# A change to a kernel

A Trainium2 kernel in raw Bass. Each change is traced through the code before it is run; then its result is given, and at the end why.

## The inputs

From the reference program:

~~~python
kernel_name = 'mk_recurrent_d1_jaxref_r4_863e00'
~~~

The reference program's inputs, by name, type and shape:

~~~text
L0_attn_src: float32 [4, 2048, 256]
L0_attn_Wq: float32 [256, 1024]
L0_attn_bq: float32 [1024]
L0_attn_Wk: float32 [256, 1024]
L0_attn_bk: float32 [1024]
L0_attn_Wv: float32 [256, 1024]
L0_attn_bv: float32 [1024]
L0_attn_Wo: float32 [1024, 256]
L0_attn_bo: float32 [256]
L0_attn_W1: float32 [256, 1024]
L0_attn_b1: float32 [1024]
L0_attn_W2: float32 [1024, 256]
L0_attn_b2: float32 [256]
L0_attn_g1: float32 [256]
L0_attn_be1: float32 [256]
L0_attn_g2: float32 [256]
L0_attn_be2: float32 [256]
L0_ffn_w_gate: float32 [704, 256]
L0_ffn_w_up: float32 [704, 256]
L0_ffn_w_down: float32 [256, 704]
~~~

## The kernel

This version passes the check below. Parts that the changes do not touch are left out, as marked.

~~~python
import numpy as np
import concourse.bass as bass
from concourse import mybir
from contextlib import ExitStack
F32 = mybir.dt.float32
F32R = mybir.dt.float32r
ALU = mybir.AluOpType
ACT = mybir.ActivationFunctionType
AX = mybir.AxisListType
NT = 64
NG = NT // 4
D = 256
NB = 4
TB = 16
GRID_LO = float(2 ** 22 + 8)
GRID_MUL = float(2 ** 22)
SHRINK = 1.0 + 3.0 * 2.0 ** -24
LN_EPS = 1e-5
DEN_EPS = 1e-6
HALF = 352
DN_TILE = 1
H_BLOCKS = ((0, 1), (2, 3, 4, 5))
CHUNKS = ((0, 4), (4, 8), (8, 11))
GU_ORDER = (((0, 1), "GU"), ((0, 0), "GU"), ((1, 0), "GU"), ((1, 1), "GU"), ((2, 1), "GU"), ((2, 0), "GU"), ((3, 0), "GU"), ((3, 1), "GU"))
GQ_LIST = [k for k, bank in GU_ORDER if bank == "QH"]
GU_LIST = [k for k, bank in GU_ORDER if bank == "GU"]
HU_ORDER = [k for k, _ in GU_ORDER]
SIGNALS = (
    "A_vT", "A_xT", "A_k", "A_G", "A_b1w", "A_wT", "A_kv", "A_M",
    "A_wsh", "A_wTh", "A_xTh", "A_Kh", "A_xh", "A_e", "A_qc", "A_gt0", "A_mh",
    "cv", "A_one", "A_wk0", "A_wk1", "A_wq", "A_vc", "A_b1c", "A_wsl", "A_wTl", "A_xTl", "A_K", "A_Kl1", "A_st", "A_xn", "A_qv", "A_qr", "A_bvm",
    "A_ks", "A_gt1", "A_kvc", "A_ml",
    "cp", "A_rs", "A_nm", "A_vt", "A_Kl0", "A_xl", "A_wv", "A_qi", "A_qp",
    "xqT", "q", "guG", "guQ", "hT", "dw", "dn", "zs", "at", "f", "h", "x1T",
    "qr", "qe", "th", "hqc", "xqc", "xqTh", "hTh", "zc", "zh", "gth", "x1Th", "ge", "geh", "xn", "lnan", "lnbn",
    "sel", "Q", "hu", "hh", "hmx", "hsc", "hrd", "xmx", "xsc", "xrd", "xqTl", "hTl", "zi", "zd", "zq", "zl", "gb",
    "x1Tl", "gel", "lna", "lnb", "fin",
    "hin", "hout", "xin", "xout", "lnap", "lnbp", "lnav", "lnbv", "lnbs", "us", "xab", "xnb", "vb2", "half", "fo", "lastp",
    "wraw", "wk0", "wk1", "bk", "wgr0", "wgr1", "wgr2", "wdr", "vec", "row", "wqr", "wv", "x0", "x1", "x2", "m0", "m1", "ksr", "ksl", "kst", "xb0", "xb1", "xs0", "xs1", "xtl", "mld", "out0", "out1",
)
class Waits:
    def __init__(self, e):
        self.e, self.seen = e, {}
    def wait_ge(self, sem, n):
        if n > self.seen.get(sem.name, 0):
            self.seen[sem.name] = n
            self.e.wait_ge(sem, n)
def f(ap):
    return ap.bitcast(F32)
def bcast(v, n):
    return v.unsqueeze(0).broadcast_to([128, n])
def mm3(e, outp, lh, ll, rh, rl, start, stop, check=False):
    e.matmul(outp, lh, rh, start=start, stop=False, skip_group_check=check)
    e.matmul(outp, lh, rl, start=False, stop=False, skip_group_check=check)
    return e.matmul(outp, ll, rh, start=False, stop=stop, skip_group_check=check)
def rows_of_16(n):
    return ((0, n - n % 16), (n - n % 16, n)) if n % 16 else ((0, n),)
def gate_up_rows(c):
    rows = []
    for t in range(*CHUNKS[c]):
        at = t * 128
        while at < t * 128 + 128:
            s, r = at // HALF, at % HALF
            n = min(t * 128 + 128 - at, HALF - r)
            row = (s // 2) * HALF + r
            last = rows[-1] if rows else None
            if n == 128 and last and last[3] == 128 and last[4] == s % 2 and last[5] + 128 * last[1] == row:
                rows[-1] = (last[0], last[1] + 1) + last[2:]
            else:
                rows.append((t, 1, at % 128, n, s % 2, row))
            at += n
    return rows
def build(nc, src, Wq, bq, Wk, bk, Wv, bv, Wo, bo, W1, b1, W2, b2, g1, be1, g2, be2,
          wg, wu, wd, out):
    src_t = src.rearrange("b (g t p) d -> (b g) p t d", p=128, t=4)
    out_t = out.rearrange("b (g t p) d -> (b g) p t d", p=128, t=4)
    m_dram = nc.dram_tensor("m_scratch", [NB, 2, 128, 8 * D], F32, kind="Internal").ap()
    xt_dram = nc.dram_tensor("xt_scratch", [NG, 2, 128, 1024], F32, kind="Internal").ap()
    kr_dram = nc.dram_tensor("kr_scratch", [NB, 1024], F32, kind="Internal").ap()
    ks_dram = nc.dram_tensor("ks_scratch", [NB, 128, 256], F32, kind="Internal").ap()
    ctx = ExitStack()
    with ctx:
        S = {n: ctx.enter_context(nc.semaphore("s_" + n)) for n in SIGNALS}
        def pb(name, cols):
            return ctx.enter_context(nc.psum_tensor(name, [128, cols], F32))
        QH, AC, GU = pb("QH", 1024), pb("AC", 1024), pb("GU", 1024)
        TT, DN = pb("TT", 512), pb("DN", 512)
        def sb(name, shape, dt=F32, scope=ctx):
            return scope.enter_context(nc.sbuf_tensor(name, shape, dt))
        sb("before_weights", [128, 24])
        wqh, wql = sb("wqh", [128, 2, 1024], F32R), sb("wql", [128, 2, 1024], F32R)
        w1h, w1l = sb("w1h", [128, 2, 1024], F32R), sb("w1l", [128, 2, 1024], F32R)
        w2h, w2l = sb("w2h", [128, 8, D], F32R), sb("w2l", [128, 8, D], F32R)
        wgh, wgl = sb("wgh", [128, 2, 1408], F32R), sb("wgl", [128, 2, 1408], F32R)
        wdh, wdl = sb("wdh", [128, 6, D], F32R), sb("wdl", [128, 5, D], F32R)
        sb("after_weights", [128, 8])
        V = ExitStack()
        am_w, sn_w, rs_w = ([sb(f"{n}{i}", [128, 88], F32, V) for i in range(3)] for n in ("am_w", "sn_w", "rs_w"))
        V.close()
        vec = {n: sb("v_" + n, [128, D]) for n in ("bo", "g1", "be1", "b2", "g2", "be2")}
        cols = sb("cols", [128, 12])
        g1c, be1c, b1c = cols[:, 0:2], cols[:, 2:4], cols[:, 4:12]
        ident = sb("ident", [128, 128])
        neg1 = sb("neg1", [128, 1])
        nhalf, eps4, neg4 = (sb(n, [128, 4]) for n in ("nhalf", "eps4", "neg4"))
        rstd, nmr = sb("rstd", [128, NT]), sb("nmr", [128, NT])
        C = ExitStack()
        rawc, vrows = sb("rawc", [128, 1408], F32, C), sb("vrows", [12, 128], F32, C)
        C.close()
        Xb0, XN = sb("xb0", [128, 4, D]), sb("XN", [128, 4, D])
        am_x, sn_x, rs_x = ([sb(f"{n}{i}", [128, 32]) for i in range(2)] for n in ("am_x", "sn_x", "rs_x"))
        A1 = ExitStack()
        raw = sb("raw", [128, 2816], F32, A1)
        wkh, wkl = sb("wkh", [128, 2, 1024], F32R, A1), sb("wkl", [128, 2, 1024], F32R, A1)
        Ex = sb("ex", [128, 1024], F32, A1)
        K_alt = sb("kah", [128, 1024], F32R, A1), sb("kal", [128, 1024], F32R, A1)
        X = [sb(f"xa{i}", [128, 4, D], F32, A1) for i in range(3)]
        U = [sb(f"u{i}", [128, 1024], F32, A1) for i in range(2)]
        Kh, Kl = sb("kh", [128, 1024], F32R, A1), sb("kl", [128, 1024], F32R, A1)
        xth = [sb(f"xth{i}", [128, 2, D], F32R, A1) for i in range(2)]
        xtl = [sb(f"xtl{i}", [128, 2, D], F32R, A1) for i in range(2)]
        xnh = [sb(f"xnh{i}", [128, D], F32R, A1) for i in range(2)]
        xnl = [sb(f"xnl{i}", [128, D], F32R, A1) for i in range(2)]
        mv = sb("mv", [128, NT, 2], F32, A1)
        bst = sb("bst", [128, 4, 6], F32, A1)
        vtm, nmA = sb("vtm", [128, 4], F32, A1), sb("nmA", [128, 4], F32, A1)
        A1.close()
        xnTh, xnTl = sb("xnTh", [128, 2, 512], F32R), sb("xnTl", [128, 2, 512], F32R)
        xa = sb("xa", [128, 512])
        dn_s, zhi = sb("dn_s", [128, 128]), sb("zhi", [128, 128], F32R)
        zd = sb("zd", [128, 512], F32R)
        sel, sel16, sg = sb("sel", [128, 8, 128], F32R), sb("sel16", [128, 16]), sb("sg", [128, 2])
        am_h = [sb(f"am_h{i}", [128, 44]) for i in range(2)]
        sn_h, rs_h = ([sb(f"{n}{i}", [128, 44]) for i in range(2)] for n in ("sn_h", "rs_h"))
        XC = sb("xc", [128, 512])
        HC = sb("hc", [128, 704])
        xqh, xql = sb("xqh", [128, 2, D], F32R), sb("xql", [128, 2, D], F32R)
        Q32 = sb("Q32", [128, 8, 512])
        EG = [sb(f"eg{i}", [128, 512]) for i in range(2)]
        HB = [sb(f"hb{i}", [128, 768]) for i in range(3)]
        bs, mvb = ({k: sb(n + k, [128, 4, w]) for k in ("lna", "lnb")} for n, w in (("bs", 6), ("mvb", 2)))
        vt, rsb = ({k: sb(n + k, [128, 4]) for k in ("lna", "lnb")} for n in ("vt", "rsb"))
        nm, nmb = sb("nm", [128, 4]), sb("nmb", [128, 4])
        ksB = sb("ksB", [128, 256])
        Mh, Ml = sb("Mh", [128, 8, D], F32R), sb("Ml", [128, 8, D], F32R)
        Xb = [Xb0, sb("xb1", [128, 4, D])]
        sb("main_rest", [128, 682])
        A2 = ExitStack()
        wv_s, wo_s = sb("wv_s", [128, 2, 1024], F32, A2), sb("wo_s", [128, 8, D], F32, A2)
        gt = sb("gt", [128, 2, 1024], F32, A2)
        wk_row, wv_row = gt[:, 0, :], gt[:, 1, :]
        wq_row = wk_row
        rawd = raw[:, 0:1408]
        ksum = sb("ksum", [128, 8], F32, A2)
        ksA = sb("ksA", [128, 256], F32, A2)
        kvt = sb("kvt", [128, 8, 128], F32, A2)
        mhl = [[sb(f"m{p}{i}", [128, 2 * D], F32R, A2) for p in "hl"] for i in range(4)]
        A2.close()
        x1 = [sb(f"x1{i}", [128, 4, D]) for i in range(2)]
        xTh, xTl = sb("xTh", [128, 2, 512], F32R), sb("xTl", [128, 2, 512], F32R)
        Gb = sb("Gb", [128, 4, D])
        RH = [sb(f"rh{i}", [128, 512], F32R) for i in range(4)]
        RL = [sb(f"rl{i}", [128, 512], F32R) for i in range(4)]
        hqh, hql = sb("hqh", [128, 6, 128], F32R), sb("hql", [128, 6, 128], F32R)
        rw3 = raw[:].rearrange("p (t k) -> p t k", k=D)
        rd3 = rawd.rearrange("p (t k) -> p t k", t=2)
        raw2 = raw[:, 0:2048]
        def k_buf(i):
            return (K_alt[0][:], K_alt[1][:]) if i % 2 else (Kh[:], Kl[:])
        def weight_turn(n):
            if n < 6:
                c, kt = n // 2, n % 2
                t0, t1 = CHUNKS[c]
                src_l = [rw3[:, t, kt * 128:(kt + 1) * 128] for t in range(t0, t1)]
                return src_l, 128, wgh[:, kt, t0 * 128:t1 * 128], wgl[:, kt, t0 * 128:t1 * 128]
            kt = n - 6
            return [rd3[:, t, min(kt * 128, 576):min(kt * 128, 576) + 128] for t in range(2)], 128, wdh[:, kt, :], wdl[:, kt, :] if kt < 5 else None
        def quant_w(k):
            if k == 3:
                return rawd, rawc[:], 88
            t0, t1 = CHUNKS[k]
            nb = (t1 - t0) * 16
            return raw[:, t0 * D:t1 * D], rawc[:, 0:nb * 16], nb
        def m_buf(b, r):
            return mhl[r][0][:], mhl[r][1][:]
        def kv_bank(b, hf):
            return AC[:, 0:512] if b == NB - 1 and hf else DN[:]
        def m_bank(b, r):
            return (DN[:], AC[:, 512:1024], AC[:, 0:512], DN[:])[r] if b == NB - 1 else DN[:]
        def blocks(v):
            return v.rearrange("p (n k) -> p n k", k=16)
        def spread(v, nb):
            return v.unsqueeze(2).broadcast_to([128, nb, 16])
        turn_at = {13: 0, 15: 1, 17: 2, 18: 3, 29: 4, 32: 5, 33: 6, 43: 7, 45: 8, 46: 9, 47: 10, 49: 11}
        quant_at = {9: 0, 11: 1, 18: 2, 27: 3}
        scale_at = {10: 0, 11: 1, 18: 2, 27: 3}
        c_at = {12: 0, 14: 1, 20: 2, 30: 3}
        up_at = {12: 0, 14: 1, 21: 2, 30: 3}
        down_at = {12: 0, 15: 1, 22: 2, 31: 3}
        in_at = {10: 0, 12: 1, 19: 2, 27: 3}
        out_at = {12: 0, 16: 1, 23: 2, 31: 3}
        rest_at = {3: 1, 6: 2, 8: 3}
        kv_at, m_at = {3: 0, 5: 1}, {6: 0, 7: 1, 9: 2, 10: 3}
        load_at = {0: 1, 4: 2, 6: 3}
        split_at = {3: 1, 6: 2, 7: 3}
        W_LATER = {1: (Wq, wqh, wql, 2), 2: (W1, w1h, w1l, 2), 3: (W2, w2h, w2l, 8)}
        WSL = (4, 6, 8, 10)
        WSH = (4, 6, 8, 9)
        def mst_done(k):
            b, r = k // 4, k % 4
            return S[f"m{r % 2}"], 32 * (2 * b + r // 2 + 1)
        def main_done(w):
            w.wait_ge(S["A_G"], 2 * NT)
            w.wait_ge(S["A_K"], 2 * NT)
            w.wait_ge(S["A_xl"], NT)
            w.wait_ge(S["xs0"], 32 * (NT // 4))
            w.wait_ge(S["xs1"], 32 * (NT // 4))
        def maps_done(w):
            w.wait_ge(S["A_M"], 4 * NB)
            w.wait_ge(S["A_ml"], 4 * NB)
            w.wait_ge(S["A_mh"], 4 * NB)
            w.wait_ge(S["A_ml"], 4 * NB)
            w.wait_ge(S["A_ks"], 4 * NB)
            w.wait_ge(S["kst"], 16 * NB)
            w.wait_ge(S["m0"], 32 * 2 * NB)
            w.wait_ge(S["m1"], 32 * 2 * NB)
        def raw_done(w):
            w.wait_ge(S["A_wT"], 12)
            w.wait_ge(S["A_qp"], 4)
        def bx_done(g):
            return S[f"xb{g % 2}"], 16 * (g // 2 + 1)
        def x_quant(pr):
            return XN[:, 2 * pr:2 * pr + 2, :].rearrange("p t d -> p (t d)")
        def turn_src(x, pr, kt, t):
            return x[:, 2 * pr + t, kt * 128:(kt + 1) * 128]
        def turn_dst(o, kt, t):
            return o[:, kt * 256 + t * 128:kt * 256 + (t + 1) * 128]
        def pair(o):
            return o.rearrange("p (k n) -> p k n", k=2)
        def h_part(v, hf):
            return v[:, H_BLOCKS[hf][0]:H_BLOCKS[hf][-1] + 1, :]
        def h_turned(hf):
            return TT[:, 0:len(H_BLOCKS[hf]) * 128].rearrange("p (k n) -> p k n", n=128)
        def gu_bank(i, hf):
            return QH if (i % 4, hf) in GQ_LIST else GU
        def gu_done(i, hf):
            g, key = i // 4, (i % 4, hf)
            if key in GQ_LIST:
                return S["guQ"], len(GQ_LIST) * g + GQ_LIST.index(key) + 1
            return S["guG"], len(GU_LIST) * g + GU_LIST.index(key) + 1
        def gu_first(g, n):
            return [len(v) * g + max([k + 1 for k, (t, _) in enumerate(v) if t < n] + [0]) for v in (GU_LIST, GQ_LIST)]
        def hh_done(i, hf):
            return 8 * (i // 4) + HU_ORDER.index((i % 4, hf)) + 1
        block = ctx.enter_context(nc.Block())
        @block.sync
        def _(e):
            w = Waits(e)
            def load_x(g):
                if g >= 3:
                    w.wait_ge(S["A_xn"], 4 * (g - 3) + 4)
                    w.wait_ge(S["A_xT"], 2 * (g - 3) + 2)
                    w.wait_ge(S["A_xh"], 4 * (g - 3) + 4)
                    w.wait_ge(S["A_xl"], 4 * (g - 3) + 4)
                e.dma_start(X[g % 3][:], src_t[g]).then_inc(S[f"x{g % 3}"], 16)
            def load_xb(g):
                if g >= 2:
                    w.wait_ge(S["fo"], g - 1)
                e.dma_start(Xb[g % 2][:], src_t[g]).then_inc(S[f"xb{g % 2}"], 16)
            def load_xn(g):
                w.wait_ge(S["q"], 8 * g)
                w.wait_ge(S["xs0"], 32 * (g + 1))
                w.wait_ge(S["xs1"], 32 * (g + 1))
                for part, v in enumerate((xnTh, xnTl)):
                    for r in range(2):
                        e.dma_start(f(v[:, :, r * 256:(r + 1) * 256]),
                                    xt_dram[g, part, :, r * 512:(r + 1) * 512].rearrange("p (k n) -> p k n", k=2)).then_inc(S["xtl"], 16)
            def load_m(b):
                if b:
                    w.wait_ge(S["at"], 8 * 4 * b)
                    w.wait_ge(S["dn"], 4 * b)
                e.dma_start(f(Mh[:].rearrange("p j d -> p (j d)")), m_dram[b, 0]).then_inc(S["mld"], 16)
                e.dma_start(f(Ml[:].rearrange("p j d -> p (j d)")), m_dram[b, 1]).then_inc(S["mld"], 16)
                e.dma_start(ksB[:], ks_dram[b]).then_inc(S["mld"], 16)
            def ks_row(b):
                w.wait_ge(S["A_gt1"], b + 1)
                e.dma_start(kr_dram[b:b + 1, :], gt[127:128, 1, :]).then_inc(S["ksr"], 16)
            def ks_cols(b):
                w.wait_ge(S["ksr"], 16 * (b + 1))
                w.wait_ge(S["A_ks"], 4 * b)
                e.dma_start(ksum[:], kr_dram[b].rearrange("(j p) -> p j", p=128), allow_slow_non_contiguous=True).then_inc(S["ksl"], 16)
            def ks_out(b):
                w.wait_ge(S["A_ks"], 4 * b + 4)
                e.dma_start(ks_dram[b], ksA[:]).then_inc(S["kst"], 16)
            def store(g):
                w.wait_ge(S["fo"], g + 1)
                e.dma_start(out_t[g], x1[g % 2][:]).then_inc(S[f"out{g % 2}"], 16)
            load_x(0)
            wk_src = Wk.rearrange("(t p) n -> p t n", p=128)
            wk_dst = raw2.rearrange("p (t n) -> p t n", t=2)
            for half in range(2):
                c = half * 512
                if half == 0:
                    e.dma_start(wk_row, bcast(Wk[D - 1], 1024)).then_inc(S["wk0"], 16)
                e.dma_start(wk_dst[:, 0, c:c + 512], wk_src[:, 0, c:c + 512]).then_inc(S[f"wk{half}"], 16)
                for p0, p1 in rows_of_16(127):
                    e.dma_start(wk_dst[p0:p1, 1, c:c + 512], wk_src[p0:p1, 1, c:c + 512]).then_inc(S[f"wk{half}"], 16)
                if half == 0:
                    e.dma_start(wk_dst[127:128, 1, :], bk.unsqueeze(0)).then_inc(S["bk"], 16)
            load_x(1)
            for i in range(NT + 2):
                if i % 4 == 2 and i // 4 + 2 < NG:
                    load_x(i // 4 + 2)
                if i in load_at:
                    n = load_at[i]
                    wt, _, _, t = W_LATER[n]
                    w.wait_ge(S["A_wsh"], WSH[n - 1])
                    w.wait_ge(S["A_wsl"], WSL[n - 1])
                    if n == 3:
                        w.wait_ge(S["A_b1w"], 1)
                    if n == 1:
                        w.wait_ge(S["A_wk0"], 2)
                        w.wait_ge(S["A_wk1"], 2)
                        wq_src, wq_dst = wt.rearrange("(t p) n -> p t n", p=128), raw2.rearrange("p (t n) -> p t n", t=2)
                        e.dma_start(wq_row, bcast(wt[D - 1], 1024)).then_inc(S["wqr"], 16)
                        e.dma_start(wq_dst[:, 0, :], wq_src[:, 0, :]).then_inc(S["wqr"], 16)
                        for p0, p1 in rows_of_16(127):
                            e.dma_start(wq_dst[p0:p1, 1, :], wq_src[p0:p1, 1, :]).then_inc(S["wqr"], 16)
                        e.dma_start(wq_dst[127:128, 1, :], bq.unsqueeze(0)).then_inc(S["wqr"], 16)
                    else:
                        e.dma_start(raw2.rearrange("p (t n) -> p t n", t=t),
                                    wt.rearrange("(t p) n -> p t n", p=128)).then_inc(S["wraw"], 16)
                if i == 0:
                    for v, r, n in ((g1, 0, 2), (be1, 2, 2), (b1, 4, 8)):
                        e.dma_start(vrows[r:r + n, :], v.rearrange("(t p) -> t p", p=128)).then_inc(S["vec"], 16)
                if i == 2:
                    e.dma_start(wv_row, bcast(Wv[D - 1], 1024)).then_inc(S["wv"], 16)
                    wv_src = Wv.rearrange("(t p) n -> p t n", p=128)
                    e.dma_start(wv_s[:, 0, :], wv_src[:, 0, :]).then_inc(S["wv"], 16)
                    for p0, p1 in rows_of_16(127):
                        e.dma_start(wv_s[p0:p1, 1, :], wv_src[p0:p1, 1, :]).then_inc(S["wv"], 16)
                    e.dma_start(wv_s[127:128, 1, :], bv.unsqueeze(0)).then_inc(S["wv"], 16)
                    e.dma_start(wo_s[:], Wo.rearrange("(j p) n -> p j n", p=128)).then_inc(S["wv"], 16)
                if i == 50:
                    raw_done(w)
                    load_xb(0)
                    load_xn(0)
# ... lines 348 to 409 left out
        def _(e):
            w = Waits(e)
            def turn_x(pr):
# ... lines 413 to 418 left out
                for kt in range(2):
                    for t in range(2):
                        last = e.transpose(TT[:, kt * 256 + t * 128:kt * 256 + (t + 1) * 128],
                                           X[g % 3][:, t0 + t, kt * 128:(kt + 1) * 128], ident[:])
                last.then_inc(S["A_xT"], 1)
            def k_half(i, half):
# ... lines 425 to 452 left out
            def turn_cols():
                w.wait_ge(S["vec"], 48)
                w.wait_ge(S["cp"], 2)
                e.transpose(DN[:, 0:12], vrows[:], ident[0:12, 0:12]).then_inc(S["A_vT"], 1)
            def be1_w1():
                w.wait_ge(S["wraw"], 16)
# ... lines 459 to 464 left out
            def turn_w(n):
# ... lines 466 to 471 left out
                for i, t in enumerate(tiles):
                    last = e.transpose(DN[0:rows, i * 128:(i + 1) * 128], t, ident[:])
                    if n == 11:
                        last = e.transpose(DN[0:64, i * 128:(i + 1) * 128], t[:, 64:128], ident[:])
                last.then_inc(S["A_wT"], 1)
            def kv_map(b, hf):
# ... lines 478 to 518 left out
            def turn_xq(g, pr):
# ... lines 520 to 525 left out
                for kt in range(2):
                    for t in range(2):
                        last = e.transpose(turn_dst(TT, kt, t), turn_src(x, 0, kt, t), ident[:])
                last.then_inc(S["xqT"], 1)
            def proj(j, wh, wl, xh, xl):
                for kt in range(2):
                    last = mm3(e, QH[:, (j % 2) * 512:(j % 2 + 1) * 512], wh[:, kt, j * 128:(j + 1) * 128],
                               wl[:, kt, j * 128:(j + 1) * 128], xh[:, kt, :], xl[:, kt, :], kt == 0, kt == 1)
                return last
# ... lines 535 to 566 left out
            def acc(j, wh, wl, tiles=range(4)):
                for t in tiles:
                    last = mm3(e, AC[:, t * D:(t + 1) * D], RH[j % 4][:, t * 128:(t + 1) * 128],
                               RL[j % 4][:, t * 128:(t + 1) * 128], wh[:, j, :], wl[:, j, :],
                               j == 0 and t % 2 == 0, j == 7, True)
                return last
# ... lines 573 to 603 left out
            def turn_x1(g, pr):
# ... lines 605 to 608 left out
                for kt in range(2):
                    for t in range(2):
                        last = e.transpose(turn_dst(o, kt, t), turn_src(x1[g % 2], pr, kt, t), ident[:])
                last.then_inc(S["x1T"], 1)
            def h_proj(g, j):
# ... lines 614 to 642 left out
            def turn_h(i, hf):
# ... lines 644 to 650 left out
                for n, k in enumerate(H_BLOCKS[hf]):
                    last = e.transpose(TT[:, n * 128:(n + 1) * 128], HB[i % 3][:, k * 128:(k + 1) * 128], ident[:])
                last.then_inc(S["hT"], 1)
            def down(i):
# ... lines 655 to 669 left out
            for _ in range(10):
                e.transpose(DN[:, 0:128], ident[:], ident[:])
            turn_x(0)
            for _ in range(18):
                e.transpose(DN[:, 0:128], ident[:], ident[:])
            k_half(0, 0)
            k_half(0, 1)
# ... lines 677 to 913 left out
        def _(e):
# ... lines 915 to 936 left out
            def wk_hi(half):
# ... lines 938 to 941 left out
                e.activation(wkh[:, 0, c:c + 512], rt[:, 0, c:c + 512], ACT.Copy).then_inc(S["A_wsh"], 1)
                e.activation(wkh[:, 1, c:c + 512], rt[:, 1, c:c + 512], ACT.Identity, bias=ident[:, 127:128]).then_inc(S["A_wsh"], 1)
            def x_hi(i):
                w.wait_ge(S["A_xn"], i + 1)
                w.wait_ge(S["A_one"], i // 4 + 1)
                if i >= 2:
                    w.wait_ge(S["A_G"], 2 * (i - 2) + 2)
                e.activation(xnh[i % 2][:], X[(i // 4) % 3][:, i % 4, :], ACT.Copy).then_inc(S["A_xh"], 1)
            def k_hi(i, half):
                c = half * 512
                w.wait_ge(S["A_K"], 2 * i + half + 1)
                if i >= 2:
                    w.wait_ge(S["A_G"], 2 * (i - 2) + half + 1)
                e.activation(k_buf(i)[0][:, c:c + 512], U[i % 2][:, c:c + 512], ACT.Copy).then_inc(S["A_Kh"], 1)
            def k_exp(i, half):
                c = half * 512
                w.wait_ge(S["A_k"], 2 * i + half + 1)
                w.wait_ge(S["cv"], 2)
                w.wait_ge(S["A_K"], 2 * (i - 1) + half + 1)
                e.activation(Ex[:, c:c + 512], QH[:, c:c + 512], ACT.Exp, bias=neg1[:, 0:1]).then_inc(S["A_e"], 1)
            def quant_abs(k):
                a, c, _ = quant_w(k)
                w.wait_ge(S["A_qi"], k + 1)
                w.wait_ge(S["A_vT"], 1)
                w.wait_ge(S["A_qr"], 2 * k)
                e.activation(c, a, ACT.Abs, scale=GRID_MUL).then_inc(S["A_qc"], 1)
            def wT_hi(n):
                tiles, rows, hi, _ = weight_turn(n)
                w.wait_ge(S["A_wT"], n + 1)
                e.activation(hi, DN[0:rows, 0:len(tiles) * 128], ACT.Copy).then_inc(S["A_wTh"], 1)
            def xT_hi(pr):
                w.wait_ge(S["A_xT"], pr + 1)
                if pr >= 2:
                    w.wait_ge(S["A_k"], 2 * (2 * pr - 2))
                    w.wait_ge(S[f"xs{pr % 2}"], 32 * (pr // 2))
                e.activation(xth[pr % 2][:], pair(TT[:]), ACT.Copy).then_inc(S["A_xTh"], 1)
# ... lines 978 to 984 left out
            def m_hi(b, r):
                k = 4 * b + r
                w.wait_ge(S["A_M"], k + 1)
                if b:
                    w.wait_ge(*mst_done(k - 4))
                e.activation(m_buf(b, r)[0], m_bank(b, r), ACT.Copy).then_inc(S["A_mh"], 1)
# ... lines 991 to 1004 left out
            def q_bank(j):
                return QH[:, (j % 2) * 512:(j % 2 + 1) * 512]
            def q_exp(g, j):
                w.wait_ge(S["q"], 8 * g + j + 1)
                w.wait_ge(S["Q"], 8 * g + j - 1)
                e.activation(EG[j % 2][:], q_bank(j), ACT.Relu).then_inc(S["qr"], 1)
                w.wait_ge(S["qr"], 8 * g + j + 1)
                e.activation(q_bank(j), q_bank(j), ACT.Exp).then_inc(S["qe"], 1)
            def ring_hi(j, src, sem):
                e.activation(RH[j % 4][:], src, ACT.Copy).then_inc(S[sem], 1)
# ... lines 1015 to 1021 left out
            def gelu(g, j):
                w.wait_ge(S["h"], 8 * g + j + 1)
                w.wait_ge(S["A_b1c"], 1)
                e.activation(q_bank(j), q_bank(j), ACT.Gelu, bias=b1c[:, j:j + 1]).then_inc(S["ge"], 1)
# ... lines 1026 to 1032 left out
            def h_hi(i, hf):
                w.wait_ge(S["hT"], 2 * i + hf + 1)
                w.wait_ge(S["dw"], i)
                e.activation(h_part(hqh, hf), h_turned(hf), ACT.Copy).then_inc(S["hTh"], 1)
# ... lines 1037 to 1046 left out
            def ln_norm(sem, g, t):
                x = x1[g % 2]
                w.wait_ge(S[sem + "p"], 2 * g + 2)
                e.activation(x[:, t, :], x[:, t, :], ACT.Identity, bias=nmb[:, t:t + 1], scale=rsb[sem][:, t:t + 1]).then_inc(S[sem + "n"], 1)
            def gate_tanh(i, hf):
                w.wait_ge(*gu_done(i, hf))
                w.wait_ge(S["hT"], 2 * (i - 2))
                e.activation(HB[i % 3][:, hf * HALF:(hf + 1) * HALF], gu_bank(i, hf)[:, 0:HALF], ACT.Tanh, scale=0.5).then_inc(S["th"], 1)
            def g_tanh(i):
                g = i // 4
                w.wait_ge(S["dw"], i + 1)
                w.wait_ge(S["us"], g)
                e.activation(Gb[:, i % 4, :], DN[:, 0:D], ACT.Tanh, scale=0.5).then_inc(S["gth"], 1)
            def h_abs(i):
                w.wait_ge(S["hin"], i + 1)
                w.wait_ge(S["hrd"], 2 * i)
                e.activation(HC[:], HB[i % 3][:, 0:704], ACT.Abs, scale=GRID_MUL).then_inc(S["hqc"], 1)
            def x_abs(g, pr):
                n = 2 * g + pr
                w.wait_ge(S["xin"], n + 1)
                w.wait_ge(S["xrd"], 2 * n)
                e.activation(XC[:], xa[:], ACT.Abs, scale=GRID_MUL).then_inc(S["xqc"], 1)
            def xq_hi(g, pr):
                n = 2 * g + pr
# ... lines 1071 to 1075 left out
            def x1_hi(g, pr):
                w.wait_ge(S["x1T"], 2 * g + pr + 1)
                e.activation(xTh[:, :, pr * 256:(pr + 1) * 256], pair(QH[:, pr * 512:(pr + 1) * 512]), ACT.Copy).then_inc(S["x1Th"], 1)
            def z_sign(g):
                w.wait_ge(S["zi"], 2 * g + 2)
                w.wait_ge(S["sel"], 6)
                w.wait_ge(S["zd"], 4 * g)
                e.activation(zhi[:], dn_s[:], ACT.Identity, scale=sg[:, 1:2]).then_inc(S["zc"], 1)
# ... lines 1084 to 1370 left out
        def _(e):
# ... lines 1372 to 1386 left out
            def ln_pair(g, p):
                x = X[g % 3]
                w.wait_ge(S[f"x{g % 3}"], 16 * (g // 3 + 1))
                w.wait_ge(S["A_st"], 8 * g)
                for t in (2 * p, 2 * p + 1):
                    e.bn_stats(bst[:, t, :], x[:, t, :]).then_inc(S["A_st"], 1)
            def ln_aggr(g):
                for t in range(4):
                    w.wait_ge(S["A_st"], 8 * g + t + 1)
                    e.bn_aggr(mv[:, 4 * g + t, :], bst[:, t, :]).then_inc(S["A_st"], 1)
            def ones_col(g):
                w.wait_ge(S["A_st"], 8 * g + 8)
                e.memset(X[g % 3][:, :, D - 1:D], 1.0).then_inc(S["A_one"], 1)
# ... lines 1400 to 1450 left out
            def quant_up(k):
                a, c, _ = quant_w(k)
                w.wait_ge(S["A_qc"], k + 1)
                e.scalar_tensor_tensor(a, c, GRID_LO, a, ALU.max, ALU.add).then_inc(S["A_qr"], 1)
            def quant_down(k):
                a, c, _ = quant_w(k)
                w.wait_ge(S["A_qr"], 2 * k + 1)
                e.scalar_tensor_tensor(a, c, GRID_LO, a, ALU.max, ALU.subtract).then_inc(S["A_qr"], 1)
# ... lines 1459 to 1495 left out
            def q_elu(g, j):
                bank, r = QH[:, (j % 2) * 512:(j % 2 + 1) * 512], EG[j % 2]
                w.wait_ge(S["qr"], 8 * g + j + 1)
                w.wait_ge(S["qe"], 8 * g + j + 1)
                w.wait_ge(S["zq"], 8 * (g - 1) + j + 1)
                e.scalar_tensor_tensor(Q32[:, j, :], bank, 1.0, r[:], ALU.min, ALU.add).then_inc(S["Q"], 1)
            def h_lo(i, hf):
                w.wait_ge(S["hT"], 2 * i + hf + 1)
                w.wait_ge(S["hTh"], 2 * i + hf + 1)
                w.wait_ge(S["dw"], i)
                e.tensor_tensor(h_part(hql, hf), h_turned(hf), f(h_part(hqh, hf)), ALU.subtract).then_inc(S["hTl"], 1)
# ... lines 1507 to 1520 left out
            def rounded(sem, v, a, c):
                e.scalar_tensor_tensor(a, c, GRID_LO, a, ALU.max, ALU.add).then_inc(S[sem], 1)
                w.wait_ge(S[sem], v + 1)
                e.scalar_tensor_tensor(a, c, GRID_LO, a, ALU.max, ALU.subtract).then_inc(S[sem], 1)
            def h_max(i):
                w.wait_ge(S["hh"], max(hh_done(i, 0), hh_done(i, 1)))
                w.wait_ge(S["hsc"], 3 * (i - 1))
                e.tensor_reduce(am_h[i % 2][:], blocks(HB[i % 3][:, 0:704]), AX.X, ALU.max, apply_absolute_value=True).then_inc(S["hmx"], 1)
            def h_scale(i):
                k = i % 2
                w.wait_ge(S["hmx"], i + 1)
                w.wait_ge(S["hout"], 2 * i - 2)
                scale("hsc", 3 * i, am_h[k][:], sn_h[k][:], rs_h[k][:], 2.0)
            def h_round(i):
                w.wait_ge(S["hqc"], i + 1)
                rounded("hrd", 2 * i, HB[i % 3][:, 0:704], HC[:])
            def x_max(g, pr):
                n = 2 * g + pr
                w.wait_ge(S["xn"], 4 * g + 2 * pr + 2)
                w.wait_ge(S["xsc"], 3 * (n - 1))
                e.tensor_reduce(am_x[pr][:], blocks(x_quant(pr)), AX.X, ALU.max, apply_absolute_value=True).then_inc(S["xmx"], 1)
            def x_scale(g, pr):
                n = 2 * g + pr
                w.wait_ge(S["xmx"], n + 1)
                w.wait_ge(S["xout"], n - 1)
                scale("xsc", 3 * n, am_x[pr][:], sn_x[pr][:], rs_x[pr][:], 1.0)
            def x_round(g, pr):
                n = 2 * g + pr
                w.wait_ge(S["xqc"], n + 1)
                rounded("xrd", 2 * n, xa[:], XC[:])
            def g_mul(i):
                w.wait_ge(S["gth"], i + 1)
                w.wait_ge(S["dw"], i + 1)
                e.scalar_tensor_tensor(Gb[:, i % 4, :], Gb[:, i % 4, :], 1.0, DN[:, 0:D], ALU.add, ALU.mult).then_inc(S["gb"], 1)
# ... lines 1555 to 1562 left out
            def xT_half(g, pr, done, hi_done, sem):
                h, l = xTh[:, :, pr * 256:(pr + 1) * 256], xTl[:, :, pr * 256:(pr + 1) * 256]
                w.wait_ge(S[done], 2 * g + pr + 1)
                w.wait_ge(S[hi_done], 2 * g + pr + 1)
                e.tensor_tensor(l, pair(QH[:, pr * 512:(pr + 1) * 512]), f(h), ALU.subtract).then_inc(S[sem], 1)
            def ln1_add(g, pr):
                bank = AC[:, pr * 512:(pr + 1) * 512]
                w.wait_ge(S["at"], 8 * g + 7 + pr)
                w.wait_ge(S["xnb"], g + 1)
                e.tensor_tensor(bank, bank, x1[g % 2][:, 2 * pr:2 * pr + 2, :].rearrange("p t d -> p (t d)"), ALU.add).then_inc(S["lna"], 1)
# ... lines 1573 to 1583 left out
            def ln1_norm(g, pr):
                w.wait_ge(S["lnap"], 2 * g + pr + 1)
                for t in (2 * pr, 2 * pr + 1):
                    e.tensor_scalar(x1[g % 2][:, t, :], AC[:, t * D:(t + 1) * D], mvb["lna"][:, t, 0:1], rsb["lna"][:, t:t + 1],
                                    ALU.subtract, ALU.mult).then_inc(S["lnan"], 1)
            def ln_add(sem, g, pr):
                v = x1[g % 2][:, 2 * pr:2 * pr + 2, :]
                w.wait_ge(S["f"], 8 * g + 8)
                w.wait_ge(S["xab"], 2 * g + 2)
                e.tensor_tensor(v, v, AC[:, pr * 512:(pr + 1) * 512].rearrange("p (t d) -> p t d", t=2), ALU.add).then_inc(S[sem], 1)
# ... lines 1594 to 1597 left out
                w.wait_ge(S["f"], 8 * g + 7 + pr)
                w.wait_ge(S["xab"], 2 * g + 2)
                w.wait_ge(S["lnbp"], 2 * g)
                w.wait_ge(S["lnbn"], 4 * g)
                e.tensor_tensor(x, x, AC[:, pr * 512:(pr + 1) * 512].rearrange("p (t d) -> p t d", t=2), ALU.add).then_inc(S["lnb"], 1)
                w.wait_ge(S["lnb"], v + 1)
                for t in (2 * pr, 2 * pr + 1):
                    e.bn_stats(b[:, t, :], x1[g % 2][:, t, :]).then_inc(S["lnb"], 1)
                for k in range(2):
                    w.wait_ge(S["lnb"], v + 2 + k)
                    e.bn_aggr(m[:, 2 * pr + k, :], b[:, 2 * pr + k, :]).then_inc(S["lnb"], 1)
            def last_rows(t):
                g = NG - 1
                x = x1[g % 2][:, t, :]
                w.wait_ge(S["lnbp"], 2 * g + t // 2 + 1)
                w.wait_ge(S["lastp"], 3 * t + 3)
                w.wait_ge(S["lnb"], 10 * g + 5 * (t // 2) + 5)
                e.scalar_tensor_tensor(x, x, mvb["lnb"][:, t, 0:1], Gb[:, t, :], ALU.subtract, ALU.mult).then_inc(S["fin"], 1)
                w.wait_ge(S["fin"], 2 * t + 1)
                e.scalar_tensor_tensor(x, x, rsb["lnb"][:, t:t + 1], XN[:, t, :], ALU.mult, ALU.add).then_inc(S["fin"], 1)
            def ln_stats(sem, g):
                x, v = x1[g % 2], 10 * g
                b, m = bs[sem], mvb[sem]
                w.wait_ge(S[sem + "p"], 2 * g)
                for t in range(4):
                    w.wait_ge(S[sem], v + 1 + t // 2)
                    e.bn_stats(b[:, t, :], x[:, t, :]).then_inc(S[sem], 1)
                for t in range(4):
                    w.wait_ge(S[sem], v + 3 + t)
                    e.bn_aggr(m[:, t, :], b[:, t, :]).then_inc(S[sem], 1)
            def den_inverse(g):
                w.wait_ge(S["dn"], g + 1)
                w.wait_ge(S["zc"], g)
                w.wait_ge(S["zd"], 4 * g)
                e.tensor_scalar(dn_s[:], DN[:, 256:384], DEN_EPS, None, ALU.add).then_inc(S["zi"], 1)
                w.wait_ge(S["zi"], 2 * g + 1)
                e.reciprocal(dn_s[:], dn_s[:]).then_inc(S["zi"], 1)
            def z_parts(g):
                w.wait_ge(S["zi"], 2 * g + 2)
                w.wait_ge(S["zc"], g + 1)
                w.wait_ge(S["sel"], 6)
                w.wait_ge(S["zs"], 8 * g)
                for t in range(4):
                    r = slice(32 * t, 32 * t + 32)
                    e.scalar_tensor_tensor(zd[r, t * 128:(t + 1) * 128], dn_s[r, :], sg[r, 0:1], f(zhi[r, :]),
                                           ALU.mult, ALU.add).then_inc(S["zd"], 1)
            def z_mul(g, j):
                bank = QH[:, (j % 2) * 512:(j % 2 + 1) * 512]
                w.wait_ge(S["zs"], 8 * g + j + 1)
                w.wait_ge(S["dn"], g + 1)
                e.tensor_tensor(bank, Q32[:, j, :], bank, ALU.mult).then_inc(S["zq"], 1)
            def z_lo(g, j):
                w.wait_ge(S["zq"], 8 * g + j + 1)
                w.wait_ge(S["zh"], 8 * g + j + 1)
                if j >= 4:
                    w.wait_ge(S["at"], 8 * g + j - 3)
                else:
                    w.wait_ge(S["f"], 8 * (g - 1) + j + 5)
                e.tensor_tensor(RL[j % 4][:], QH[:, (j % 2) * 512:(j % 2 + 1) * 512], f(RH[j % 4][:]), ALU.subtract).then_inc(S["zl"], 1)
            def gelu_lo(g, j):
                w.wait_ge(S["ge"], 8 * g + j + 1)
                w.wait_ge(S["geh"], 8 * g + j + 1)
                w.wait_ge(S["f"] if j >= 4 else S["at"], 8 * g + (j - 3 if j >= 4 else j + 5 if j < 2 else 8))
                e.tensor_tensor(RL[j % 4][:], QH[:, (j % 2) * 512:(j % 2 + 1) * 512], f(RH[j % 4][:]), ALU.subtract).then_inc(S["gel"], 1)
            e.memset(neg1[:], -1.0).then_inc(S["cv"], 1)
            e.memset(ksA[:], 0.0).then_inc(S["cv"], 1)
            def wk_less(half):
                c, rt = half * 512, raw2.rearrange("p (t n) -> p t n", t=2)
                w.wait_ge(S["wk0"], 64)
                if half:
                    w.wait_ge(S["wk1"], 48)
                for t, rows in ((0, 128), (1, 127)):
                    e.tensor_tensor(rt[0:rows, t, c:c + 512], rt[0:rows, t, c:c + 512], wk_row[0:rows, c:c + 512],
                                    ALU.subtract).then_inc(S[f"A_wk{half}"], 1)
            def wq_less(t):
                rows = 127 if t else 128
                wq_raw = raw2[0:rows, t * 1024:(t + 1) * 1024]
                w.wait_ge(S["wqr"], 80)
                e.tensor_tensor(wq_raw, wq_raw, wq_row[0:rows, :], ALU.subtract).then_inc(S["A_wq"], 1)
            def wk_lo(half):
                c, rt = half * 512, raw2.rearrange("p (t n) -> p t n", t=2)
                w.wait_ge(S[f"A_wk{half}"], 2)
                w.wait_ge(S["bk"], 16)
                w.wait_ge(S["cp"], 2)
                w.wait_ge(S["A_wsh"], 2 * half + 1)
                e.tensor_tensor(wkl[:, 0, c:c + 512], rt[:, 0, c:c + 512], f(wkh[:, 0, c:c + 512]), ALU.subtract).then_inc(S["A_wsl"], 1)
                w.wait_ge(S["A_wsh"], 2 * half + 2)
                e.scalar_tensor_tensor(wkl[:, 1, c:c + 512], rt[:, 1, c:c + 512], ident[:, 127:128], f(wkh[:, 1, c:c + 512]),
                                       ALU.add, ALU.subtract).then_inc(S["A_wsl"], 1)
            def extra_dve(i):
                if i == 60:
                    raw_done(w)
                    x_max(0, 0)
                    x_scale(0, 0)
                if i == 62:
                    x_max(0, 1)
                    x_scale(0, 1)
                b, r = i // TB - 1, i % TB
                if i == 3:
                    w.wait_ge(S["A_vT"], 1)
                    e.tensor_copy(cols[:], DN[:, 0:12]).then_inc(S["A_vc"], 1)
                if i == 6:
                    w.wait_ge(S["A_b1w"], 1)
                    e.tensor_tensor(b1c, b1c, DN[:, 0:8], ALU.add).then_inc(S["A_b1c"], 1)
                if i == 5:
                    e.memset(kvt[:], 0.0).then_inc(S["A_bvm"], 1)
                if i - 1 in turn_at:
                    wT_lo(turn_at[i - 1])
                if b >= 0 and r == 2:
                    g_out(b)
                if b >= 0 and r == 7:
                    k_sums(b)
                if b >= 0 and r - 1 in kv_at:
                    kv_out(b, kv_at[r - 1])
                if b >= 0 and r - 1 in m_at:
                    m_lo(b, m_at[r - 1])
            def late_dve(i):
                if i == 2:
                    wq_less(0)
                    wq_less(1)
                if i in up_at:
                    quant_up(up_at[i])
                if i in down_at:
                    quant_down(down_at[i])
                if i in quant_at:
                    quant_max(quant_at[i])
                if i in scale_at:
                    quant_scale(scale_at[i])
                if i in split_at:
                    m = W_LATER[split_at[i]][3] // 2
                    split_w(split_at[i], 0, m, 2 * m)
                if i in rest_at:
                    m = W_LATER[rest_at[i]][3] // 2
                    split_w(rest_at[i], m, 2 * m, 2 * m)
            ln_pair(0, 0)
            ln_pair(0, 1)
            ln_aggr(0)
            ones_col(0)
            w.wait_ge(S["A_nm"], 1)
            wk_less(0)
            wk_less(1)
            wk_lo(0)
            xT_lo(0)
            wk_lo(1)
            for g in range(NG):
                a, b, c, d = 4 * g, 4 * g + 1, 4 * g + 2, 4 * g + 3
                if g:
                    extra_dve(c - 4)
                    k_elu(c - 4, 0)
                if g:
                    k_lo(b - 4)
                    k_elu(c - 4, 1)
                    late_dve(c - 4)
                if g:
                    xT_lo(2 * g)
                    extra_dve(d - 4)
                    k_elu(d - 4, 0)
                    k_elu(d - 4, 1)
                    k_lo(c - 4)
                    late_dve(d - 4)
                extra_dve(a)
                k_elu(a, 0)
                k_elu(a, 1)
                if 0 < g < NG - 1:
                    ln_pair(g + 1, 0)
                if g:
                    k_lo(d - 4)
                    late_dve(a)
                if 0 < g < NG - 1:
                    ln_pair(g + 1, 1)
                xT_lo(2 * g + 1)
                extra_dve(b)
                k_elu(b, 0)
                if not g:
                    ln_pair(1, 0)
                k_elu(b, 1)
                k_lo(a)
                if not g:
                    ln_pair(1, 1)
                if g + 1 < NG:
                    ln_aggr(g + 1)
                    ones_col(g + 1)
                late_dve(b)
            extra_dve(NT - 2)
            k_elu(NT - 2, 0)
            k_lo(NT - 3)
            k_elu(NT - 2, 1)
            late_dve(NT - 2)
            extra_dve(NT - 1)
            k_elu(NT - 1, 0)
            k_elu(NT - 1, 1)
            k_lo(NT - 2)
            late_dve(NT - 1)
            k_lo(NT - 1)
            late_dve(NT)
            extra_dve(NT)
            extra_dve(NT + 1)
            extra_dve(NT + 2)
            main_done(w)
            w.wait_ge(S["cp"], 2)
            e.memset(f(zd[:]), 0.0).then_inc(S["sel"], 1)
            e.tensor_reduce(sel16[:], ident[:].rearrange("p (k m) -> p m k", k=8), AX.X, ALU.add).then_inc(S["sel"], 1)
            e.tensor_reduce(sg[:], ident[:].rearrange("p (k s m) -> p s k m", k=4, s=2), AX.XY, ALU.add).then_inc(S["sel"], 1)
            w.wait_ge(S["sel"], 3)
            e.tensor_copy(sel[:].rearrange("p j (s n) -> p (j s) n", s=2), sel16[:].unsqueeze(2).broadcast_to([128, 16, 64])).then_inc(S["sel"], 1)
            e.tensor_copy(sg[:, 0:1], sg[:, 1:2]).then_inc(S["sel"], 1)
            w.wait_ge(S["sel"], 5)
            e.tensor_scalar(sg[:, 1:2], sg[:, 0:1], -2.0, 1.0, ALU.mult, ALU.add).then_inc(S["sel"], 1)
            q_elu(0, 0)
            x_round(0, 0)
            kv_out(NB - 1, 0)
            q_elu(0, 1)
            kv_out(NB - 1, 1)
            q_elu(0, 2)
            q_elu(0, 3)
            m_lo(NB - 1, 0)
            xq_lo(0, 0)
            m_lo(NB - 1, 1)
            m_lo(NB - 1, 2)
            q_elu(0, 4)
            q_elu(0, 5)
            gate_mul(0, 1)
            k_sums(NB - 1)
            m_lo(NB - 1, 3)
            x_round(0, 1)
            q_elu(0, 6)
            q_elu(0, 7)
            gate_mul(0, 0)
            h_max(0)
            den_inverse(0)
            z_parts(0)
            gate_mul(1, 0)
            z_mul(0, 0)
            z_mul(0, 1)
            maps_done(w)
            z_lo(0, 0)
            h_scale(0)
            z_lo(0, 1)
            gate_mul(1, 1)
            z_mul(0, 2)
            z_mul(0, 3)
            xq_lo(0, 1)
            h_max(1)
            z_lo(0, 2)
            z_lo(0, 3)
            h_round(0)
            z_mul(0, 4)
            z_mul(0, 5)
            z_lo(0, 4)
            z_lo(0, 5)
            z_mul(0, 6)
            z_mul(0, 7)
            h_lo(0, 0)
            z_lo(0, 6)
            z_lo(0, 7)
            gate_mul(2, 1)
            h_scale(1)
            h_lo(0, 1)
            ln1_add(0, 0)
            ln1_stats(0, 0)
            ln1_add(0, 1)
            ln1_stats(0, 1)
            ln1_norm(0, 0)
            ln1_norm(0, 1)
            gate_mul(2, 0)
            xT_half(0, 0, "x1T", "x1Th", "x1Tl")
            xT_half(0, 1, "x1T", "x1Th", "x1Tl")
            h_round(1)
            gate_mul(3, 0)
            h_max(2)
            gelu_lo(0, 0)
            gelu_lo(0, 1)
            h_scale(2)
            gate_mul(3, 1)
            gelu_lo(0, 2)
            gelu_lo(0, 3)
            h_lo(1, 0)
            h_max(3)
            h_scale(3)
            gelu_lo(0, 4)
            h_lo(1, 1)
            g_mul(0)
            h_round(2)
            x_max(1, 0)
            gelu_lo(0, 5)
            gelu_lo(0, 6)
            gelu_lo(0, 7)
            x_scale(1, 0)
            q_elu(1, 0)
            h_lo(2, 0)
            x_round(1, 0)
            g_mul(1)
            q_elu(1, 1)
            h_round(3)
            h_lo(2, 1)
            q_elu(1, 2)
            q_elu(1, 3)
            x_max(1, 1)
            ln_add("lnb", 0, 0)
            ln_add("lnb", 0, 1)
            xq_lo(1, 0)
            x_scale(1, 1)
            ln_stats("lnb", 0)
            q_elu(1, 4)
            q_elu(1, 5)
            gate_mul(4, 1)
            x_round(1, 1)
            q_elu(1, 6)
            q_elu(1, 7)
            gate_mul(4, 0)
            h_max(4)
            den_inverse(1)
            z_parts(1)
            gate_mul(5, 0)
            z_mul(1, 0)
            h_lo(3, 0)
            z_mul(1, 1)
            z_lo(1, 0)
            h_scale(4)
            z_lo(1, 1)
            h_lo(3, 1)
            g_mul(2)
            gate_mul(5, 1)
            z_mul(1, 2)
            z_mul(1, 3)
            xq_lo(1, 1)
            h_max(5)
            z_lo(1, 2)
            z_lo(1, 3)
            h_round(4)
            z_mul(1, 4)
            z_mul(1, 5)
            z_lo(1, 4)
            z_lo(1, 5)
            g_mul(3)
            z_mul(1, 6)
            z_mul(1, 7)
            h_lo(4, 0)
            z_lo(1, 6)
            z_lo(1, 7)
            gate_mul(6, 1)
            h_scale(5)
            h_lo(4, 1)
            ln1_add(1, 0)
            ln1_stats(1, 0)
            ln1_add(1, 1)
            ln1_stats(1, 1)
            ln1_norm(1, 0)
            ln1_norm(1, 1)
            gate_mul(6, 0)
            xT_half(1, 0, "x1T", "x1Th", "x1Tl")
            xT_half(1, 1, "x1T", "x1Th", "x1Tl")
            h_round(5)
            gate_mul(7, 0)
            h_max(6)
            gelu_lo(1, 0)
            gelu_lo(1, 1)
            h_scale(6)
            gate_mul(7, 1)
            gelu_lo(1, 2)
            gelu_lo(1, 3)
            h_lo(5, 0)
            h_max(7)
            h_scale(7)
            gelu_lo(1, 4)
            h_lo(5, 1)
            g_mul(4)
            h_round(6)
            for g in range(1, NG - 1):
                a, b, c, d = 4 * g, 4 * g + 1, 4 * g + 2, 4 * g + 3
                x_max(g + 1, 0)
                gelu_lo(g, 5)
                gelu_lo(g, 6)
                gelu_lo(g, 7)
                x_scale(g + 1, 0)
                q_elu(g + 1, 0)
                h_lo(c, 0)
                x_round(g + 1, 0)
                g_mul(b)
                q_elu(g + 1, 1)
                h_round(d)
                h_lo(c, 1)
                q_elu(g + 1, 2)
                q_elu(g + 1, 3)
                x_max(g + 1, 1)
                ln_add("lnb", g, 0)
                ln_add("lnb", g, 1)
                xq_lo(g + 1, 0)
                x_scale(g + 1, 1)
                ln_stats("lnb", g)
                q_elu(g + 1, 4)
                q_elu(g + 1, 5)
                gate_mul(a + 4, 1)
                x_round(g + 1, 1)
                q_elu(g + 1, 6)
                q_elu(g + 1, 7)
                gate_mul(a + 4, 0)
                h_max(a + 4)
                den_inverse(g + 1)
                z_parts(g + 1)
                gate_mul(b + 4, 0)
# ... lines 1999 to 2070 left out
        def _(e):
# ... lines 2072 to 2098 left out
            def quant_in(k):
                a, _, nb = quant_w(k)
                w.wait_ge(S["A_qv"], 8 * k + 8)
                e.tensor_tensor(blocks(a), blocks(a), spread(rs_w[k % 3][:, 0:nb], nb), ALU.mult).then_inc(S["A_qi"], 1)
            def quant_out(k):
                a, _, nb = quant_w(k)
                w.wait_ge(S["A_qr"], 2 * k + 2)
                e.tensor_tensor(blocks(a), blocks(a), spread(sn_w[k % 3][:, 0:nb], nb), ALU.mult).then_inc(S["A_qp"], 1)
            def x_plus_bo(g):
                w.wait_ge(S["xn"], 4 * g + 4)
                if g >= 2:
                    w.wait_ge(S[f"out{g % 2}"], 16 * (g // 2))
                e.tensor_tensor(x1[g % 2][:], XN[:], vec["bo"][:].unsqueeze(1).broadcast_to([128, 4, D]), ALU.add).then_inc(S["xnb"], 1)
            def h_in(i):
                hb = blocks(HB[i % 3][:, 0:704])
                w.wait_ge(S["hsc"], 3 * i + 3)
                e.tensor_tensor(hb, hb, spread(rs_h[i % 2][:], 44), ALU.mult).then_inc(S["hin"], 1)
# ... lines 2116 to 2121 left out
            def x_in(g, pr):
                n = 2 * g + pr
                w.wait_ge(S["xsc"], 3 * n + 3)
                w.wait_ge(S["xqT"], n)
                e.tensor_tensor(blocks(xa[:]), blocks(x_quant(pr)), spread(rs_x[pr][:], 32), ALU.mult).then_inc(S["xin"], 1)
            def x_out(g, pr):
                n = 2 * g + pr
                w.wait_ge(S["xrd"], 2 * n + 2)
                e.tensor_tensor(blocks(xa[:]), blocks(xa[:]), spread(sn_x[pr][:], 32), ALU.mult).then_inc(S["xout"], 1)
# ... lines 2131 to 2170 left out
            def rows4(n):
                return vec[n][:].unsqueeze(1).broadcast_to([128, 4, D])
# ... lines 2173 to 2187 left out
            def final_mul(g):
                w.wait_ge(S["gb"], 4 * g + 4)
                w.wait_ge(S["lnbs"], 2 * g + 2)
                e.tensor_tensor(x1[g % 2][:], Gb[:], x1[g % 2][:], ALU.mult).then_inc(S["us"], 1)
            def final_add(g):
                w.wait_ge(S["us"], g + 1)
                e.tensor_tensor(x1[g % 2][:], x1[g % 2][:], Xb[g % 2][:], ALU.add).then_inc(S["fo"], 1)
            e.memset(ident[:], 0.0).then_inc(S["cp"], 1)
            w.wait_ge(S["cp"], 1)
            e.affine_select(out=ident[:], in_=ident[:], compare_op=ALU.not_equal, fill=1.0, base=0,
                            pattern=[[-1, 128]], channel_multiplier=1).then_inc(S["cp"], 1)
            e.memset(nhalf[:], -0.5).then_inc(S["cp"], 1)
            e.memset(eps4[:], LN_EPS).then_inc(S["cp"], 1)
            e.memset(neg4[:], -1.0).then_inc(S["cp"], 1)
            def wv_less(t):
                rows = 127 if t else 128
                w.wait_ge(S["wv"], 96)
                e.tensor_tensor(wv_s[0:rows, t, :], wv_s[0:rows, t, :], wv_row[0:rows, :], ALU.subtract).then_inc(S["A_wv"], 1)
# ... lines 2206 to 2308 left out
_INS = ["src", "Wq", "bq", "Wk", "bk", "Wv", "bv", "Wo", "bo", "W1", "b1", "W2", "b2", "g1", "be1", "g2", "be2"]
_FFN = ["w_gate", "w_up", "w_down"]
def kernel(**inputs):
# ... lines 2312 to 2317 left out
    for name in ["L0_attn_" + n for n in _INS] + ["L0_ffn_" + n for n in _FFN]:
        a = _np.ascontiguousarray(inputs[name])
        arrays[f"in_{name}"] = a
        args.append(nc.dram_tensor(f"in_{name}", a.shape, _mybir.dt.from_np(a.dtype), kind="ExternalInput").ap())
    out = nc.dram_tensor("out_0", (4, 2048, 256), _mybir.dt.float32, kind="ExternalOutput").ap()
# ... lines 2323 to 2326 left out
~~~

## The check

Each version is built for the chip and then run in the instruction-level simulator with its race detector on. The run must end, and the outputs must be finite and agree with the reference within bounds. A version can fail by a data race, a semaphore race, a deadlock, NaN or inf, wrong values, a read of memory that it has not written, or a refusal by the build. The simulator fills memory that was never written with NaN and refuses most reads of bytes that still belong to an earlier tile.

## Change 1, to the kernel above

~~~diff
--- before.py
+++ after.py
@@ -1795,6 +1795,8 @@
             extra_dve(NT + 2)
             main_done(w)
             w.wait_ge(S["cp"], 2)
+            e.transpose(XC[:, 0:128], ident[:])
+            e.transpose(XC[0:64, 0:128], ident[64:128, :])
             e.memset(f(zd[:]), 0.0).then_inc(S["sel"], 1)
             e.tensor_reduce(sel16[:], ident[:].rearrange("p (k m) -> p m k", k=8), AX.X, ALU.add).then_inc(S["sel"], 1)
             e.tensor_reduce(sg[:], ident[:].rearrange("p (k s m) -> p s k m", k=4, s=2), AX.XY, ALU.add).then_inc(S["sel"], 1)
~~~

### Trace

1. The diff has one hunk, in the vector engine's stream after `main_done(w)` and `w.wait_ge(S["cp"], 2)`. It adds `e.transpose(XC[:, 0:128], ident[:])` and `e.transpose(XC[0:64, 0:128], ident[64:128, :])`. Buffers touched: `XC` (SBUF, [128, 512] F32), read-only `ident` ([128, 128] F32). No semaphore is incremented, no PSUM bank is touched.

2. Which engine is `e`? The surrounding lines are `e.memset(f(zd[:]), 0.0)`, `e.tensor_reduce`, `e.reciprocal` in `den_inverse`, and `e.bn_stats`; the function names are `late_dve` and `extra_dve`. So `e` is VectorE. The Trainium skill's VectorE page says the DVE transpose works on independent 32x32 blocks, SBUF to SBUF. Shapes: first [128, 128] to [128, 128], both multiples of 32. Second: input `ident[64:128, :]` is [64, 128], output `XC[0:64, 0:128]` is [64, 128]. With blocks transposed in place on the grid, equal shapes are consistent. A full-matrix transpose would want [128, 64], but that is not what this engine does. Dtypes are both F32. No printed line shows a 4-byte refusal, and the skill does not state a dtype limit for this path.

3. Is the second one's partition start legal? Input starts at partition 64, output at partition 0, each a quadrant boundary with 64 partitions. One SBUF input only, so the two-input quadrant hang clause (`is_A`) does not apply to it.

4. Is `ident` written before the read? The Pool stream does `e.memset(ident[:], 0.0).then_inc(S["cp"], 1)`, waits `cp` 1, then `affine_select` increments `cp` to 2. The wait `w.wait_ge(S["cp"], 2)` stands in front. `Waits` skips it when already seen (`wk_lo` waited on it), which is still an order on this queue. Increments 3 to 5 come from the later memsets of the same engine, so value 2 cannot come from them ahead of the first two.

5. Do the two added writes collide with each other? Both write `XC[0:64, 0:128]` with no semaphore between them. Is same-engine write-after-write a race to the detector? The VectorE page says that after each op the next does not start until the pipe empties, and that the engine's queue is strict FIFO; its warning concerns read-after-write. Here nothing reads `XC` between the two. The first reads `ident` only, as does the second. A checker that demands a semaphore for same-engine write-after-write would object; the kernel shows how it treats that case at `rounded`, where a wait stands between two ops, though there the second also reads what the first wrote.

6. Who else uses `XC`? `x_abs` on ScalarE: `w.wait_ge(S["xin"], n + 1)`, then writes all of `XC`. `x_round` reads it after `xqc`. For n = 0: `xin` 1 comes from Pool's `x_in(0, 0)`, which waits `xsc` 3. `xsc` comes from `x_scale(0, 0)`, called in `extra_dve` at `i == 60`, before the added lines in the vector stream. So is ScalarE's write to `XC` ordered after the added transposes? Nothing on that chain follows them: `x_scale(0, 0)` completes at i = 60, then `x_in` waits `xsc` 3 and `xqT` 0, and `x_abs` waits `xin` 1 and `xrd` 0.

7. Could ScalarE's own program order supply the edge? Its call of `x_abs(0, 0)` lies in left-out lines. It may follow a `main_done(w)` there, but that waits on increments raised before the added instructions, such as `A_K`, `A_G` and `A_xl`. The vector stream increments `sel` after the transposes; `z_sign` waits `sel` 6, but VectorE needs `xqc` 1 much earlier: `x_round(0, 0)` stands right after `q_elu(0, 0)`, while `den_inverse` and `zi` 2 come later. `q_elu(0, 0)` increments `Q` to 1; `q_exp(0, 2)` waits on `Q` 1, so ScalarE would be ordered only if `x_abs(0, 0)` followed `q_exp(0, 2)`. But the vector engine runs `q_elu(0, 0)` before `x_round(0, 0)`, so a late `x_abs` is possible without deadlock, yet unlikely to be designed.

8. What of older bytes at `XC`'s address? After `A1.close()` the region overlaps A1's buffers (`raw`, `wkh`, `X` and others). `main_done` covers the main pass users, `A_G`, `A_K`, `A_xl`, and the spill stores `xs0`, `xs1`; `raw_done` covers `raw`. Those waits precede the transposes.

9. Effect if the race lands: `XC` holds identity data in columns 0 to 127 instead of absolute values, or the order is benign. The transposes' result is never consumed; `x_abs` overwrites all 512 columns. Either way the detector sees write against write.

10. Weighing: the operands look legal and initialized. The unordered pair is VectorE's transposes against ScalarE's `x_abs(0, 0)` on `XC`, with no increment on the added instructions and the enabling `xsc` raised earlier. Only ScalarE's unseen place could close it. The forecast is a data race, with a build refusal second.

Verdict before the run: it fails with a data race (chance of passing: 22 in 100).

### Result

The version failed with a data race.

~~~text
RaceCondition: Single-core race (core 0)
WRITE(xc) without proper synchronization with prior op WRITE(xc) which is DVE instruction #490, but this WRITE is only synchronized with DVE instructions through #488.
Prior Instruction I-18325 : DVE StreamTranspose wait:S[s_xs1]>=512 out=[dt.float32@xc_set:[[512, 128], [1, 128]]] in=[dt.float32@ident_set:[[128, 128], [1, 128]]] 
Current Instruction I-18326 : DVE StreamTranspose out=[dt.float32@xc_set:[[512, 64], [1, 128]]] in=[dt.float32@ident_set+8192:[[128, 64], [1, 128]]] 
~~~

## Trying a fix

Step 5 raised this pair but left it undecided: I-18325, DVE instruction #490, writes `XC[:, 0:128]`; I-18326 rewrites partitions 0 to 63 of it, synchronized only through #488. The `s_xs1` wait belongs to I-18325 and comes from `main_done`. The second added line sets it off, since queue order alone does not order the two completions. Step 6 named a second gap: nothing orders `x_abs(0, 0)` on ScalarE against either write. A repair must supply a counted wait between the transposes and an order on both sides against `x_abs`. Waiting in `x_abs(0, 0)` might deadlock if its unseen call precedes work that `main_done` needs. After `x_round(0, 0)`, `xrd` 2 ends the earlier use, and only later `x_abs` calls need wait. `A_one` ends at 16, so 17 and 18 are free.

~~~diff
--- before.py
+++ after.py
@@ -1066,4 +1066,6 @@
                 w.wait_ge(S["xin"], n + 1)
                 w.wait_ge(S["xrd"], 2 * n)
+                if n:
+                    w.wait_ge(S["A_one"], NG + 2)
                 e.activation(XC[:], xa[:], ACT.Abs, scale=GRID_MUL).then_inc(S["xqc"], 1)
             def xq_hi(g, pr):
@@ -1796,6 +1798,4 @@
             main_done(w)
             w.wait_ge(S["cp"], 2)
-            e.transpose(XC[:, 0:128], ident[:])
-            e.transpose(XC[0:64, 0:128], ident[64:128, :])
             e.memset(f(zd[:]), 0.0).then_inc(S["sel"], 1)
             e.tensor_reduce(sel16[:], ident[:].rearrange("p (k m) -> p m k", k=8), AX.X, ALU.add).then_inc(S["sel"], 1)
@@ -1808,4 +1808,8 @@
             q_elu(0, 0)
             x_round(0, 0)
+            w.wait_ge(S["xrd"], 2)
+            e.transpose(XC[:, 0:128], ident[:]).then_inc(S["A_one"], 1)
+            w.wait_ge(S["A_one"], NG + 1)
+            e.transpose(XC[0:64, 0:128], ident[64:128, :]).then_inc(S["A_one"], 1)
             kv_out(NB - 1, 0)
             q_elu(0, 1)
~~~

The second transpose now waits for the first at `A_one` 17, both follow the reads counted by `xrd` 2, and `x_abs(0, 1)` overwrites `XC` only after 18. The transposes wait for nothing that a later `x_abs` supplies, so no cycle arises. The main risks are a left-out increment of `A_one`, a left-out user of `XC`, or an objection to the 64-partition transpose. The sixteen printed `ones_col` calls make the count likely right. Chance of passing: 88 in 100.

The patched version passed the check.

The run confirms the count-17 wait between the transposes, checked in the simulator and not on a chip. The patch cures the fault and keeps the overlap in `XC`, but gives up the place before `memset(f(zd[:]))` and makes ScalarE wait from `x_abs(0, 1)` on. The move and that wait were not tested alone. "nothing orders" `x_abs(0, 0)` holds for printed lines only; its call is left out, so that gap is a guess. The try's "A repair must supply a counted wait" is too strict: transposes whose outputs do not overlap would not form the reported pair either. Its "queue order alone does not order the two completions" is the detector's rule for this queue, not a finding on a chip.

## Why change 1 failed

The message shows that for the detector, issue order on the vector engine's queue does not order two writes to the same bytes; a semaphore wait that is ordered after the earlier write, or an explicit drain between them, must. This is not so on every queue: TensorE's loop of `e.transpose(DN[:, 0:128], ident[:], ident[:])` rewrites the same bytes with no wait in between, and the kernel passes. Before the change `XC` had one printed writer, `x_abs`, whose rewrites `xrd` orders.

By the held-instruction model on the Trainium skill's VectorE page, which no vendor document describes, the second transpose is held: it reads from partition 64, the first from partition 0. So by that model the two writes land in order, and no harm on a chip is indicated from this pair.

The trace in hindsight. The outcome was right but by a wrong cause: the trace blamed ScalarE's `x_abs(0, 0)`, while the message names the two transposes. Step 5 raised the real pair and did not follow it to the failure, leaning on "the next does not start until the pipe empties". Step 5 is also false in crediting the strict FIFO to the VectorE page: the TensorE and PSUM pages state it. It leaves out the VectorE page's limit that a next op that is not held starts earlier.

Step 10 is false in "The unordered pair is VectorE's transposes against ScalarE's `x_abs(0, 0)`", since the pair reported is the two transposes. It is false again in "Only ScalarE's unseen place could close it": no place of `x_abs` orders the two transposes, and even for the pair the trace had in mind, the left-out place of Pool's `x_in(0, 0)` could matter as well.

Step 9 is false in "The transposes' result is never consumed" for the bad order that it names: if `x_abs(0, 0)` wrote first, `x_round(0, 0)` would read the transposes' bytes. Step 8 names `raw` and `X` among the buffers under `XC`; by the printed sizes, if the bytes of `A1` are reused in order, `XC` lies over `wkh` and `wkl` only.

Steps 6 and 7 rested on the left-out call of `x_abs`. Whether that pair also races at the first place was not run: the patched version puts the transposes after `x_round(0, 0)`, which waits for `x_abs(0, 0)`, and holds later `x_abs` calls until `A_one` 18. The result shows the build accepted both transposes.

To carry over. When instructions are added, compare their output ranges with each other as well as with older users: two overlapping writes on the vector queue are reported as a race, even if nothing reads the bytes, unless a semaphore wait ordered after the earlier write, or an explicit drain between the two, stands before the later one. An increment that nothing waits on does not help, nor does a wait that the earlier write does not precede.
